# A change to a kernel

A Trainium2 kernel in raw Bass for eight cores. Each change is traced through the code before it is run; then its result is given, and at the end why.

## The inputs

From the reference program:

~~~python
kernel_name = 'mk_recurrent_d1_jaxref_r8_241f96'
_drawn_inputs = setup_inputs
def setup_inputs(seed: int=0):
    np.random.seed(seed)
    _w = jnp.asarray
    def _L0_attn_setup():
        import jax, jax.numpy as jnp
        import numpy as np
        H = 512
        D = H // 4
        key = jax.random.key(seed)
        k1, k2, k3, k4, k5 = jax.random.split(key, 5)
        x = jax.random.normal(k1, (4, 512, H), dtype=jnp.float32)
        s_in = 1.0 / np.sqrt(H)
        Wqkv = jax.random.normal(k2, (H, 3 * D), dtype=jnp.float32) * s_in
        bqkv = jax.random.normal(k3, (3 * D,), dtype=jnp.float32) * 0.01
        Wo = jax.random.normal(k4, (D, H), dtype=jnp.float32) * (1.0 / np.sqrt(D))
        bo = jax.random.normal(k5, (H,), dtype=jnp.float32) * 0.01
        return {'x': x, 'Wqkv': Wqkv, 'bqkv': bqkv, 'Wo': Wo, 'bo': bo}
    _L0_attn_in = _L0_attn_setup()
    def _L0_ffn_setup():
        import jax, jax.numpy as jnp
        import numpy as np
        H = 512
        I = 1792
        G = 128
        def dequant(q, s, g=G):
            O, In = q.shape
            return (q.reshape(O, In // g, g).astype(s.dtype) * s[:, :, None]).reshape(O, In)
        key = jax.random.key(seed)
        ks = jax.random.split(key, 7)
        x = jax.random.normal(ks[0], (2, 256, H), dtype=jnp.float32)
        def mk_qlinear(kq, ksc, out_d, in_d):
            q = jax.random.randint(kq, (out_d, in_d), -8, 8, dtype=jnp.int32)
            s = jax.random.uniform(ksc, (out_d, in_d // G), dtype=jnp.float32, minval=0.005, maxval=0.02)
            return (q, s)
        gate_q, gate_s = mk_qlinear(ks[1], ks[2], I, H)
        up_q, up_s = mk_qlinear(ks[3], ks[4], I, H)
        down_q, down_s = mk_qlinear(ks[5], ks[6], H, I)
        return {'x': x, 'gate_q': gate_q, 'gate_s': gate_s, 'up_q': up_q, 'up_s': up_s, 'down_q': down_q, 'down_s': down_s}
    _L0_ffn_in = _L0_ffn_setup()
    _d = {'L0_attn_x': _L0_attn_in['x'], 'L0_attn_Wqkv': _L0_attn_in['Wqkv'], 'L0_attn_bqkv': _L0_attn_in['bqkv'], 'L0_attn_Wo': _L0_attn_in['Wo'], 'L0_attn_bo': _L0_attn_in['bo'], 'L0_ffn_gate_q': _L0_ffn_in['gate_q'], 'L0_ffn_gate_s': _L0_ffn_in['gate_s'], 'L0_ffn_up_q': _L0_ffn_in['up_q'], 'L0_ffn_up_s': _L0_ffn_in['up_s'], 'L0_ffn_down_q': _L0_ffn_in['down_q'], 'L0_ffn_down_s': _L0_ffn_in['down_s']}
    _x0 = _d['L0_attn_x']
    _d['L0_attn_x'] = jax.random.normal(jax.random.fold_in(jax.random.key(seed), 1), (1, 2048, 512), dtype=_x0.dtype)
    del _x0
    return _d
def setup_inputs(seed=0):
    import zlib
    import numpy as np
    out = dict(_drawn_inputs(seed))
    spreads = {}
    factors = {'L0_attn_bo': 2.688}
    for name, (base, spread) in spreads.items():
        noise = np.random.default_rng([zlib.crc32(name.encode()), seed]).standard_normal(out[name].shape)
        drawn = base * np.exp(spread * noise) if base else spread * noise
        out[name] = jnp.asarray(drawn.astype(out[name].dtype))
    for name, factor in factors.items():
        out[name] = (out[name] * factor).astype(out[name].dtype)
    return out
~~~

## The kernel

This version passes the check below. Parts that the changes do not touch are left out, as marked.

~~~python
from contextlib import ExitStack
import concourse.bass as bass
from concourse import mybir
F32 = mybir.dt.float32
F16 = mybir.dt.float16
BF16 = mybir.dt.bfloat16
I32 = mybir.dt.int32
ALU = mybir.AluOpType
ACT = mybir.ActivationFunctionType
AX_X = mybir.AxisListType.X
AX_XY = mybir.AxisListType.XY
CORES = 8
P = 128
ROWS = 2048
OWN = ROWS // CORES
HID = 512
D = HID // 4
INNER = 1792
LN_EPS = 1e-5
HT = HID // P
OT = INNER // P
RT = ROWS // P
QT = OWN // P
BANK = 512
GROUPS = ((0, 2), (2, 4), (4, 8), (8, 12), (12, 16))
NG = len(GROUPS)
# ... lines 27 to 29 left out
PAIRS = OT // 2
GATE_AT = 0
UP_AT = GATE_AT + OT * HT
DOWN_AT = UP_AT + OT * HT
BO_AT = DOWN_AT + HT * OT
# ... lines 35 to 44 left out
INVERSE_BITS = float((127 + 127) << 23)
SPLITS = ((0, 0), (0, 1), (1, 0))
POOL_LAST, DVE_LAST = (0, 1), (2, 3)
P_RING = 4
S_RING = 5
PV_LAG = 4
H_RING = 3
Y_RING = 4
# ... lines 53 to 58 stand in the diff
    def down(tile):
        return [("y", tile, j) for j in range(HT)]
    steps = []
    for u in range(PAIRS):
        gu = gate_up(u)
        if u == 0:
            steps.append(gu)
        elif u == 1:
            steps.append(gu + down(0) + down(1))
# ... lines 68 to 95 stand in the diff
    return kind != "y" and tile in POOL_ADDS and at == HT - 1
def both_added(tile):
# ... lines 98 to 104 stand in the diff
        gate16 = sb("gate16", [P, HT, INNER], F16)
        up16 = sb("up16", [P, HT, INNER], F16)
        down16 = sb("down16", [P, OT, HID], F16)
        cols = sb("cols", [P, COLUMNS], F32)
        gate_col = cols[:, GATE_AT:UP_AT].rearrange("p (o g) -> p o g", g=HT)
        up_col = cols[:, UP_AT:DOWN_AT].rearrange("p (o g) -> p o g", g=HT)
        down_col = cols[:, DOWN_AT:BO_AT].rearrange("p (j t) -> p j t", t=OT)
        bo_col = cols[:, BO_AT:BQKV_AT]
        bqkv_col = cols[:, BQKV_AT:COLUMNS]
        gate_dq = sb("gate_dq", [P, OT, HT], F32)
        up_dq = sb("up_dq", [P, OT, HT], F32)
        down_dq = sb("down_dq", [P, HT, OT], F32)
# ... lines 117 to 121 left out
        ident = sb("ident", [P, P], F32)
# ... lines 123 to 132 left out
        unfit = sb("unfit", [P, 4], F32)
# ... lines 134 to 138 left out
        xnT = sb("xnT", [P, 2, HT, ROWS], F16)
        bn6 = sb("bn6", [P, RT, 6], F32)
        mean_var = sb("mean_var", [P, RT, 2], F32)
        var_eps = sb("var_eps", [P, RT], F32)
        minus_mean = sb("minus_mean", [P, RT], F32)
        minus_half = sb("minus_half", [P, RT], F32)
        x_add = sb("x_add", [P, RT], F32)
# ... lines 146 to 152 stand in the diff
        q16 = sb("q16", [P, 2, OWN], F16)
        k16 = sb("k16", [P, 2, ROWS], F16)
        v16 = sb("v16", [P, 2, RT, D + 1], F16)
        max_parts = sb("max_parts", [P, QT, NG], F32)
        max_col = sb("max_col", [P, QT], F32)
        max_less = sb("max_less", [P, QT], F32)
        neg_max = sb("neg_max", [P, OWN], F16)
        p16 = sb("p16", [P, P_RING, 2, 2, OWN], F16)
# ... lines 161 to 165 left out
        g32 = sb("g32", [P, G_RING, 2, OWN], F32)
        u32 = sb("u32", [P, G_RING, 2, OWN], F32)
        silu32 = sb("silu32", [P, 2, OWN], F32)
        h32 = sb("h32", [P, 2, 2, OWN], F32)
        h16 = sb("h16", [P, H_RING, 2, 2, OWN], F16)
        y_part = sb("y_part", [P, Y_RING, HT, OWN], F32)
        bank = [ctx.enter_context(nc.psum_tensor(f"bank{b}", [P, BANK], F32)) for b in range(8)]
        k_ps, v_ps, max_ps, q_ps = bank[2], bank[3], bank[4:6], bank[6]
# ... lines 174 to 179 stand in the diff
            rstd_ready xn_ready xn_act_ready xn_transposed xn_hi_ready xn_lo_ready q_product
            k_product v_product q32_ready k32_ready q_hi_ready q_lo_ready
# ... lines 182 to 189 stand in the diff
        def drained(item):
            if drained_by_vector(item):
                return s["dve_drained"], DVE_ITEMS.index(item) + 1
            return s["act_drained"], ACT_ITEMS.index(item) + 1
        def produced(item):
            return s["ffn_product"], FFN_ITEMS.index(item) // 2 + 1
        def ffn_out(item):
            pair, half = divmod(FFN_ITEMS.index(item), 2)
            held = ffn_ps[(pair - AHEAD) % F_RING]
            if pair < AHEAD:
                held = bank[7] if pair % 2 == 0 else bank[6] if pair < EARLY else bank[5]
            return held[:, half * OWN:(half + 1) * OWN]
        def silu_of(u):
# ... lines 203 to 208 stand in the diff
            return bank[xT_at(t)].rearrange("p (i r) -> p i r", r=P)
        def early(pair):
            return FFN_ITEMS[2 * pair:2 * pair + 2]
        def tiles_of(c):
            return range(*GROUPS[c])
        def rows_of(c):
            return slice(GROUPS[c][0] * P, GROUPS[c][1] * P)
# ... lines 216 to 219 left out
        outv = outT.rearrange("(j p) r -> p j r", p=P)
        block = ctx.enter_context(nc.Block())
        @block.sync
        def _(sp):
            xv = x.rearrange("(t p) h -> p t h", p=P)
            for c in range(NG):
                t0, t1 = GROUPS[c]
# ... lines 227 to 232 stand in the diff
            sp.wait_ge(s["out_stored"], 16 * (1 + len(DVE_LAST)))
        @block.gpsimd
        def _(pool):
            nc.gpsimd.memset(ones16[:], 1.0).then_inc(s["ones_ready"], 1)
            nc.gpsimd.memset(ones_rows[:], 1.0).then_inc(s["ones_ready"], 1)
            nc.gpsimd.memset(ident[:], 0.0).then_inc(s["ident_zeroed"], 1)
            nc.gpsimd.memset(shift_up[:], float(2 ** SHIFT_EXP)).then_inc(s["consts_ready"], 1)
# ... lines 240 to 246 left out
            nc.gpsimd.memset(ysum[:], 0.0).then_inc(s["ysum_zeroed"], 1)
# ... lines 248 to 252 left out
            def scale_w(m):
                part = slice(m * D, (m + 1) * D)
                pool.wait_ge(s["fit_ready"], 1)
                nc.gpsimd.tensor_scalar(wqkv32[:, :, part], wqkv32[:, :, part], fit[:, 0:1], 0.0,
                                        ALU.mult, ALU.add).then_inc(s["w_scaled"], 1)
            def w_lo(m, n):
# ... lines 259 to 261 left out
                nc.gpsimd.tensor_tensor(wqkv16[:, 1, :, part], wqkv32[:, :, part],
                                        wqkv16[:, 0, :, part], ALU.subtract).then_inc(s["wqv_ready"], 1)
# ... lines 264 to 290 left out
            def add_y(tile):
                js = [j for j in range(HT) if not drained_by_vector(("y", tile, j))]
                pool.wait_ge(*drained(("y", tile, js[-1])))
                if tile == 0:
                    pool.wait_ge(s["ysum_zeroed"], 1)
                else:
                    pool.wait_ge(s["y_added"], tile)
                nc.gpsimd.tensor_tensor(ysum[:, js[0]:], ysum[:, js[0]:],
                                        y_part[:, tile % Y_RING, js[0]:], ALU.add
                                        ).then_inc(s["y_added"], 1)
            def h_lo(u):
                pool.wait_ge(s["h_hi_ready"], u + 1)
                nc.gpsimd.tensor_tensor(h16[:, u % H_RING, 1], h32[:, u % 2], h16[:, u % H_RING, 0],
                                        ALU.subtract).then_inc(s["h_lo_ready"], 1)
            def add_gate_up(tile):
                for n, (kind, dst) in enumerate((("g", g32), ("u", u32))):
                    pool.wait_ge(*drained((kind, tile, HT - 1)))
                    pool.wait_ge(*drained((kind, tile, HT - 2)))
                    nc.gpsimd.tensor_tensor(dst[:, tile // 2 % G_RING, tile % 2, :],
                                            dst[:, tile // 2 % G_RING, tile % 2, :],
                                            y_part[:, tile % Y_RING, n, :], ALU.add
                                            ).then_inc(s["gu_added"], 1)
# ... lines 313 to 340 left out
            for u in range(MAIN, len(FFN_STEPS)):
                if u == MAIN:
                    add_gate_up(FIRST_Y)
                if u < PAIRS:
                    h_lo(u - 1)
# ... lines 346 to 352 stand in the diff
            pool.wait_ge(s["final_silu"], j1)
            pool.wait_ge(s["attn_stored"], j1)
            nc.gpsimd.tensor_tensor(ysum[:, j0:j1], ysum[:, j0:j1], attnT[:, j0:j1], ALU.mult
                                    ).then_inc(s["final_pool_scaled"], 1)
            pool.wait_ge(s["final_pool_scaled"], 1)
            nc.gpsimd.tensor_tensor(x_res[:, j0:j1], ysum[:, j0:j1], x_res[:, j0:j1], ALU.add
                                    ).then_inc(s["final_pool_ready"], 1)
        @block.scalar
        def _(act):
            act.dma_start(wqkv32[:], wqkv.rearrange("(i p) f -> p i f", p=P)
                          ).then_inc(s["weights_landed"], 16)
            act.dma_start(cols[:], columns).then_inc(s["scales_landed"], 16)
# ... lines 365 to 369 left out
            def w_hi(m):
                part = slice(m * D, (m + 1) * D)
                if m == 1:
                    nc.scalar.activation(wqkv16[:, 0, :, part], wqkv32[:, :, part], ACT.Copy,
                                         scale=fit[:, 0:1]).then_inc(s["w_hi_ready"], 1)
# ... lines 375 to 378 left out
            def store_q():
                act.wait_ge(s["q_product"], 1)
                args = dict(scale=qkv_unscale[:, 0:1], bias=bqkv_sc[:, 0:1])
# ... lines 382 to 385 left out
            def store_k_hi(c):
                act.wait_ge(s["k_product"], c + 1)
                nc.scalar.activation(k16[:, 0, rows_of(c)], k_ps[:, 0:width(c)], ACT.Identity,
                                     scale=qkv_unscale[:, 0:1], bias=bqkv_sc[:, 1:2]
                                     ).then_inc(s["k_hi_ready"], 1)
            def store_k32(c):
                if c >= 2:
                    act.wait_ge(s["k_lo_ready"], c - 1)
                nc.scalar.activation(k32[:, c % 2, 0:width(c)], k_ps[:, 0:width(c)], ACT.Identity,
                                     scale=qkv_unscale[:, 0:1], bias=bqkv_sc[:, 1:2]
                                     ).then_inc(s["k32_ready"], 1)
            def store_v(c):
                act.wait_ge(s["v_product"], c + 1)
                nc.scalar.activation(v16[:, 0, GROUPS[c][0]:GROUPS[c][1], 0:D],
                                     v_ps[:, 0:width(c)].rearrange("p (t d) -> p t d", d=D), ACT.Copy,
                                     scale=qkv_unscale[:, 0:1]).then_inc(s["v_hi_ready"], 1)
            def normalise(t):
                act.wait_ge(s["rstd_ready"], group_of(t) + 1)
                nc.scalar.activation(x_rows[:, t, :], x_rows[:, t, :], ACT.Identity,
                                     scale=x_mul[:, t:t + 1], bias=x_add[:, t:t + 1]
                                     ).then_inc(s["xn_act_ready"], 1)
            def drain(item):
                kind, tile, at = item
                act.wait_ge(*produced(item))
                if kind == "y":
                    if tile >= Y_RING:
                        act.wait_ge(s["y_added"], tile - Y_RING + 1)
                    if tile in POOL_ADDS:
                        act.wait_ge(s["gu_added"], both_added(tile))
                    dst, scale = y_part[:, tile % Y_RING, at, :], down_dq[:, at, tile:tile + 1]
                elif added_by_pool(item):
                    if tile >= Y_RING:
                        act.wait_ge(s["y_added"], tile - Y_RING + 1)
                    dst, scale = ((y_part[:, tile % Y_RING, 0, :], gate_dq) if kind == "g" else
                                  (y_part[:, tile % Y_RING, 1, :], up_dq))
                    scale = scale[:, tile, at:at + 1]
                else:
                    if tile // 2 >= G_RING:
                        act.wait_ge(s["h_ready"], tile // 2 - G_RING + 1)
                    dst = (g32 if kind == "g" else u32)[:, tile // 2 % G_RING, tile % 2, :]
                    scale = (gate_dq if kind == "g" else up_dq)[:, tile, at:at + 1]
# ... lines 427 to 440 left out
            def h_hi(u):
                act.wait_ge(s["h_ready"], u + 1)
                if u >= H_RING:
                    act.wait_ge(*produced(("y", 2 * (u - H_RING) + 1, HT - 1)))
                nc.scalar.activation(h16[:, u % H_RING, 0], h32[:, u % 2], ACT.Copy
                                     ).then_inc(s["h_hi_ready"], 1)
# ... lines 447 to 510 left out
            def store_attention(j):
                act.wait_ge(s["attn_product"], j + 1)
                src = (tail_ps, o_ps)[j // 2][:, (j % 2) * OWN:(j % 2 + 1) * OWN]
                nc.scalar.activation(attnT[:, j, :], src, ACT.Identity, scale=attn_unscale[:, 0:1],
                                     bias=bo_col[:, j:j + 1]).then_inc(s["attn_stored"], 1)
            u_last = PAIRS - 1
            def last_silu(b):
                act.wait_ge(*drained(("g", 2 * u_last + b, HT - 1)))
                act.wait_ge(s["h_ready"], u_last)
                nc.scalar.activation(silu_of(u_last)[:, b], g32[:, u_last % G_RING, b], ACT.Silu
                                     ).then_inc(s["silu_done"], 1)
            def last_h_hi(b):
                act.wait_ge(s["h_ready"], u_last + b + 1)
                act.wait_ge(*produced(("y", 2 * (u_last - H_RING) + 1, HT - 1)))
                nc.scalar.activation(h16[:, u_last % H_RING, 0, b], h32[:, u_last % 2, b], ACT.Copy
                                     ).then_inc(s["h_hi_ready"], 1)
            for u in range(MAIN, len(FFN_STEPS)):
                for n, item in enumerate(i for i in FFN_STEPS[u] if not drained_by_vector(i)):
                    if n == 2 and u < PAIRS:
# ... lines 530 to 552 stand in the diff
        @block.vector
        def _(dve):
            small = [0]
            def chain(op):
                small[0] += 1
                op.then_inc(s["dve_small"], 1)
                dve.wait_ge(s["dve_small"], small[0])
# ... lines 560 to 566 left out
            def moments(c):
                dve.wait_ge(s["stats_ready"], c + 1)
                for t in tiles_of(c):
                    last = nc.vector.bn_aggr(mean_var[:, t, :], bn6[:, t, :])
                last.then_inc(s["moments_ready"], 1)
# ... lines 572 to 589 left out
            def split_v(c):
                dve.wait_ge(s["v_hi_ready"], c + 1)
                t0, t1 = GROUPS[c]
                nc.vector.scalar_tensor_tensor(v16[:, 1, t0:t1, 0:D],
                                               v_ps[:, 0:width(c)].rearrange("p (t d) -> p t d", d=D),
                                               qkv_unscale[:, 0:1], v16[:, 0, t0:t1, 0:D],
                                               ALU.mult, ALU.subtract).then_inc(s["v_lo_ready"], 1)
# ... lines 597 to 602 left out
            def reduce_scores(c):
                for qt in range(QT):
                    item = c * QT + qt
                    dve.wait_ge(s["max_product"], item + 1)
                    nc.vector.reduce_max(max_parts[:, qt, c:c + 1], max_ps[item % 2][:, 0:width(c)], AX_X
                                         ).then_inc(s["max_reduced"], 1)
# ... lines 609 to 635 stand in the diff
                    dve.wait_ge(s["gu_added"], both_added(2 * u))
                if 2 * u + 1 in POOL_ADDS:
                    dve.wait_ge(s["gu_added"], both_added(2 * u + 1))
                else:
                    dve.wait_ge(*drained(("u", 2 * u + 1, HT - 1)))
                if u >= 2:
                    dve.wait_ge(s["h_lo_ready"], u - 1)
                nc.vector.tensor_tensor(h32[:, u % 2], silu_of(u), u32[:, u % G_RING], ALU.mult
                                        ).then_inc(s["h_ready"], 1)
# ... lines 645 to 663 left out
            nc.vector.reduce_max(row_max[:], turned_ps[0:4, :], AX_X).then_inc(s["row_max_ready"], 1)
# ... lines 665 to 676 left out
            powers_of_two(slice(0, 3)).then_inc(s["fit_ready"], 1)
# ... lines 678 to 720 left out
            dve.wait_ge(s["max_reduced"], NG * QT)
            nc.vector.reduce_max(max_col[:], max_parts[:], AX_X).then_inc(s["max_done"], 1)
            dve.wait_ge(s["max_done"], 1)
            nc.vector.tensor_scalar(max_less[:], max_col[:], shift_less[:, 0:1], -(2.0 ** -SHIFT_EXP),
                                    ALU.subtract, ALU.mult).then_inc(s["max_moved"], 1)
            dve.wait_ge(s["max_moved"], 1)
            for qt in range(QT):
                last = nc.vector.tensor_scalar(neg_max[:, qt * P:(qt + 1) * P], ident[:],
                                               max_less[:, qt:qt + 1], None, ALU.mult)
            last.then_inc(s["shift_ready"], 1)
            def fit_wo():
                dve.wait_ge(s["wo_absmax_spread"], 1)
                chain(nc.vector.tensor_copy(bound[:, 3:4], spread_ps[:, 0:1]))
                powers_of_two(slice(3, 4)).then_inc(s["wo_fit_ready"], 1)
                dve.wait_ge(s["wo_fit_ready"], 1)
                chain(nc.vector.tensor_scalar(unfit[:, 3:4].bitcast(I32), fit[:, 3:4].bitcast(I32), -1.0,
                                              INVERSE_BITS, ALU.mult, ALU.add))
                nc.vector.tensor_tensor(attn_unscale[:], unfit[:, 3:4], unfit[:, 1:2], ALU.mult)
            def wo_lo():
# ... lines 740 to 745 stand in the diff
            split_v(4)
            for kp in range(KP):
                if kp < 3:
                    accumulate_early(13 + kp)
                dve.wait_ge(s["p_hi_ready"], kp + 1)
                dve.wait_ge(s["exp_done"], kp + 1)
                nc.vector.tensor_tensor(p16[:, kp % P_RING, 1], scores_of(kp),
                                        p16[:, kp % P_RING, 0], ALU.subtract
                                        ).then_inc(s["p_lo_ready"], 1)
# ... lines 755 to 764 stand in the diff
                nc.vector.reciprocal(inv_sum[:], sums[:, :, D]).then_inc(s["sum_inverted"], 1)
                dve.wait_ge(s["sum_inverted"], 1)
                for qt in range(QT):
                    last = nc.vector.tensor_scalar(o_norm[:, qt, :], sums[:, qt, 0:D],
                                                   inv_sum[:, qt:qt + 1], None, ALU.mult)
                last.then_inc(s["o_scaled"], 1)
            def split_o():
                dve.wait_ge(s["o_hi_ready"], 1)
# ... lines 773 to 783 stand in the diff
                dve.wait_ge(*drained(("u", 2 * u_last + b, HT - 1)))
                dve.wait_ge(s["h_lo_ready"], u_last - 1)
                nc.vector.tensor_tensor(h32[:, u_last % 2, b], silu_of(u_last)[:, b], u32[:, u_last % G_RING, b],
                                        ALU.mult).then_inc(s["h_ready"], 1)
            def last_h_lo(b):
                dve.wait_ge(s["h_hi_ready"], u_last + b + 1)
                nc.vector.tensor_tensor(h16[:, u_last % H_RING, 1, b], h32[:, u_last % 2, b],
                                        h16[:, u_last % H_RING, 0, b], ALU.subtract
                                        ).then_inc(s["last_h_lo_ready"], 1)
            for u in range(MAIN, len(FFN_STEPS)):
                for n, item in enumerate(i for i in FFN_STEPS[u] if drained_by_vector(i)):
                    if u == MAIN and n == 5:
                        normalise_o()
                    if n == (4 if u == MAIN else 3) and u < PAIRS:
# ... lines 798 to 821 stand in the diff
            def transpose_xn(t):
                if t in ACT_NORMALISES:
                    pe.wait_ge(s["xn_act_ready"], ACT_NORMALISES.index(t) + 1)
                else:
                    pe.wait_ge(s["xn_ready"], POOL_NORMALISES.index(t) + 1)
# ... lines 827 to 829 left out
                for i in range(HT):
                    last = nc.tensor.transpose(bank[xT_at(t)][:, i * P:(i + 1) * P],
                                               x_rows[:, t, i * P:(i + 1) * P], ident[:])
                last.then_inc(s["xn_transposed"], 1)
# ... lines 834 to 842 left out
                nc.tensor.matmul(spread_ps, ones_rows[:], row_diag[:], start=True, stop=True
                                 ).then_inc(s["absmax_spread"], 1)
            def turn_wo_absmax():
                pe.wait_ge(s["max_reduced"], QT * NG)
# ... lines 847 to 854 stand in the diff
                for i in range(HT):
                    for w, a in SPLITS:
                        last = nc.tensor.matmul(out, wqkv16[:, w, i, w0:w0 + D], xnT[:, a, i, rows],
                                                start=(i == 0 and (w, a) == (0, 0)),
                                                stop=(i == HT - 1 and (w, a) == (1, 0)))
                return last
            def project_q():
                pe.wait_ge(s["wqv_ready"], 1)
                project(q_ps[:, 0:OWN], 0, slice(0, OWN)).then_inc(s["q_product"], 1)
# ... lines 864 to 870 left out
            def project_v(c, tiles):
# ... lines 872 to 876 left out
                for t in tiles:
                    n = t - GROUPS[c][0]
                    for i in range(HT):
                        for a, w in SPLITS:
                            last = nc.tensor.matmul(v_ps[:, n * D:(n + 1) * D],
# ... lines 882 to 885 left out
                if tiles[-1] == GROUPS[c][1] - 1:
                    last.then_inc(s["v_product"], 1)
            def max_scores(c):
# ... lines 889 to 892 left out
                for qt in range(QT):
                    item = c * QT + qt
                    if item >= 2:
                        pe.wait_ge(s["max_reduced"], item - 1)
# ... lines 897 to 899 left out
            def wait_for_pair(pair):
                for item in FFN_ITEMS[2 * pair:2 * pair + 2]:
                    pe.wait_ge(*drained(item))
            def ffn_product(item):
                kind, tile, at = item
                n = FFN_ITEMS.index(item)
                pair = n // 2
                if n % 2 == 0:
# ... lines 908 to 913 left out
                    elif pair == EARLY + 1:
                        pe.wait_ge(s["max_reduced"], QT * NG)
# ... lines 916 to 920 left out
                            pe.wait_ge(s["gate_rest_landed"], 16)
                            pe.wait_ge(s["up_rest_landed"], 16)
                        pe.wait_ge(s["p_lo_ready"], KP - S_RING + 1 + pair - AHEAD)
# ... lines 924 to 933 stand in the diff
                    if kind == "y":
                        w = down16[:, tile, at * P:(at + 1) * P]
                        moving = h16[:, tile // 2 % H_RING, part, tile % 2, :]
                    else:
                        w = (gate16 if kind == "g" else up16)[:, at, tile * P:(tile + 1) * P]
                        moving = xnT[:, part, at, 0:OWN]
# ... lines 940 to 945 stand in the diff
            pe.wait_ge(s["ones_ready"], 2)
            keep_busy(WARM)
            pe.wait_ge(s["ident_ready"], 1)
# ... lines 949 to 993 left out
            def scores(kp):
                if kp == 0:
                    pe.wait_ge(s["k_lo_ready"], NG)
# ... lines 997 to 999 left out
                if kp == 4:
                    pe.wait_ge(s["max_reduced"], QT * NG)
# ... lines 1002 to 1009 left out
            def subtract_maximum(kp):
# ... lines 1011 to 1013 left out
                for b in range(2):
                    last = nc.tensor.matmul(score_ps[kp % S_RING][:, b * OWN:(b + 1) * OWN], shift_up[:],
                                            neg_max[:], start=False, stop=(b == 1))
                last.then_inc(s["score_product"], 1)
            def weighted_values(kp):
                if kp == 0:
                    pe.wait_ge(s["v_ones_ready"], 2)
                    pe.wait_ge(s["v_lo_ready"], NG)
                    wait_for_pair(EARLY - 1)
                pe.wait_ge(s["p_lo_ready"], kp + 1)
                for b in range(2):
                    for qt in range(QT):
                        for n, (w, a) in enumerate(SPLITS):
                            last = nc.tensor.matmul(o_ps[:, qt * (D + 1):(qt + 1) * (D + 1)],
# ... lines 1028 to 1032 left out
                last.then_inc(s["pv_product"], 1)
            def transpose_o():
                pe.wait_ge(s["o_scaled"], 1)
                wait_for_pair(AHEAD - 2)
                for qt in range(QT):
                    last = nc.tensor.transpose(tail_ps[:, qt * P:(qt + 1) * P], o_norm[:, qt, :], ident[:])
                last.then_inc(s["o_transposed"], 1)
            def attention_out():
                pe.wait_ge(s["wo_ready"], 1)
                pe.wait_ge(s["o_lo_ready"], 1)
                for j in range(HT):
                    out = (tail_ps, o_ps)[j // 2][:, (j % 2) * OWN:(j % 2 + 1) * OWN]
                    for n, (a, b) in enumerate(SPLITS):
                        last = nc.tensor.matmul(out, wo16[:, a, j * P:(j + 1) * P], o16[:, b, :],
                                                start=(n == 0), stop=(n == 2))
                    last.then_inc(s["attn_product"], 1)
            for kp in range(3):
                scores(kp)
                early_product(10 + kp)
            for kp in range(KP):
                if kp >= 3:
# ... lines 1054 to 1059 stand in the diff
                if kp >= KP - 3:
                    early_product(EARLY + kp - (KP - 3))
                if kp == PV_LAG:
                    spread_wo_absmax()
# ... lines 1064 to 1066 left out
            for kp in range(KP - PV_LAG, KP):
# ... lines 1068 to 1070 left out
                if kp < KP - 1:
                    ffn_product(FFN_ITEMS[made])
                    ffn_product(FFN_ITEMS[made + 1])
                    made += 2
            for n, item in enumerate(FFN_ITEMS):
                if n >= made:
                    ffn_product(item)
                if n == 2 * AHEAD + 17:
# ... lines 1079 to 1084 stand in the diff
    import concourse.bacc as bacc
    from concourse.bass_utils import run_bass_kernel_spmd
    def columns(a, width):
        a = np.asarray(a).reshape(-1, P, width)
# ... lines 1089 to 1102 left out
    for core in range(CORES):
        r0 = core * OWN
        own_first = np.concatenate([x[r0:], x[:r0]])
        maps.append({"x": np.ascontiguousarray(own_first),
                     "xT": np.ascontiguousarray(x[r0:r0 + OWN].T), **shared})
# ... lines 1108 to 1115 stand in the diff
~~~

## The check

Each version is built for the chip and then run in the instruction-level simulator with its race detector on. The run must end, and the outputs must be finite and agree with the reference within bounds. A version can fail by a data race, a semaphore race, a deadlock, NaN or inf, wrong values, a read of memory that it has not written, or a refusal by the build. The simulator fills memory that was never written with NaN and refuses most reads of bytes that still belong to an earlier tile.

## Change 1, to the kernel above

~~~diff
--- before.py
+++ after.py
@@ -53,6 +53,10 @@
 G_RING = 3
 F_RING = 5
 WARM = 80
+WHOLE_FROM = 8
+WHOLE = OT - WHOLE_FROM
+DOWN_EXP = 10
+DOWN_BITS = float((127 + DOWN_EXP + 127) << 23)
 def ffn_items():
     def gate_up(u):
         return [(kind, 2 * u + b, g) for b in range(2) for g in range(HT) for kind in "gu"]
@@ -68,28 +72,22 @@
         elif u == 2:
             steps.append(gu)
         else:
-            ys = down(2 * u - 4) + down(2 * u - 3)
-            if u < PAIRS - 1:
-                steps.append([item for n in range(HT) for item in gu[4 * n:4 * n + 4] + ys[2 * n:2 * n + 2]])
-            else:
-                steps.append(gu[:4] + ys[:2] + gu[4:8] + ys[2:4] + gu[8:] + ys[4:])
-    steps.append(down(OT - 4) + down(OT - 3))
-    last = down(OT - 2) + down(OT - 1)
-    last.sort(key=lambda item: item[2] // 2)
-    steps.append(last)
+            ys = [item for tile in (2 * u - 4, 2 * u - 3) if tile < WHOLE_FROM for item in down(tile)]
+            steps.append([item for n in range(HT) for item in gu[4 * n:4 * n + 4] + ys[2 * n:2 * n + 2]])
     return steps
 FFN_STEPS = ffn_items()
 FFN_ITEMS = [item for step in FFN_STEPS for item in step]
-APART_Y = (9, 10, 11, 12)
 FIRST_Y = 4
 EARLY = FIRST_Y * HT
 POOL_ADDS = (0, 1, 2, 4, 5)
 AHEAD = EARLY + HT
 MAIN = 2
+SCALE_AT = {MAIN: (2, 7), MAIN + 1: (5, 10), MAIN + 2: (5,)}
+SCALE_ORDER = [(u, n) for u in SCALE_AT for n in SCALE_AT[u]]
 def drained_by_vector(item):
     kind, tile, at = item
     if kind == "y":
-        return tile == OT - 1 or (tile in APART_Y and at < 2)
+        return False
     return 0 < at < (HT - 1 if tile in POOL_ADDS else HT)
 def added_by_pool(item):
     kind, tile, at = item
@@ -98,7 +96,7 @@
     return 2 * POOL_ADDS.index(tile) + 2
 DVE_ITEMS = [i for i in FFN_ITEMS if drained_by_vector(i)]
 ACT_ITEMS = [i for i in FFN_ITEMS if not drained_by_vector(i)]
-def build(nc, x, xT, wqkv, wo, columns, gate_q, up_q, down_q, outT):
+def build(nc, x, xT, wqkv, wo, columns, gate_q, up_q, down_q, down_rows, outT):
     with ExitStack() as ctx:
         def sb(name, shape, dt, scope=ctx):
             return scope.enter_context(nc.sbuf_tensor(name, shape, dt))
@@ -146,7 +144,15 @@
         x_mul = sb("x_mul", [P, RT], F32)
         attnT = sb("attnT", [P, HT, OWN], F32)
         ysum = sb("ysum", [P, HT, OWN], F32)
-        ysum_apart = sb("ysum_apart", [P, 2, OWN], F32)
+        down_max = sb("down_max", [P, HT], F32)
+        down_fit = sb("down_fit", [P, HT], F32)
+        down_unfit = sb("down_unfit", [P, HT], F32)
+        y_scale = sb("y_scale", [P, HT], F32)
+        down_sc = sb("down_sc", [P, WHOLE, HT], F32)
+        rows_hi = sb("rows_hi", [WHOLE * HT, P], BF16)
+        rows_lo = sb("rows_lo", [WHOLE * HT, P], F16)
+        down_hi = sb("down_hi", [P, WHOLE, HID], BF16)
+        down_lo = sb("down_lo", [P, WHOLE, HID], F16)
         x_res = sb("x_res", [P, HT, OWN], F32)
         q32 = sb("q32", [P, OWN], F32)
         k32 = sb("k32", [P, 2, BANK], F32)
@@ -174,6 +180,7 @@
         score_ps, o_ps, tail_ps = bank[0:S_RING], bank[6], bank[7]
         turned_ps, spread_ps = bank[5][:, 0:P], bank[5][:, P:P + 4]
         ffn_ps, silu_ps = (bank[3], bank[4], bank[0], bank[1], bank[2]), bank[5]
+        y_ps, rows_ps, last_ps = bank[6:8], bank[5][0:WHOLE * HT, 2 * P:3 * P], bank[4]
         names = """weights_landed wo_landed scales_landed residual_landed gate_landed up_landed gate_rest_landed up_rest_landed
             down_landed out_stored ident_zeroed ident_ready ones_ready v_ones_ready consts_ready absmax_ready absmax_turned row_max_ready row_diag_ready absmax_spread wo_absmax_ready wo_absmax_turned wo_max_ready wo_absmax_spread fit_ready wo_fit_ready w_scaled w_hi_ready wk_ready wqv_ready
             wo_hi_ready wo_ready qkv_scales_ready scales_ready stats_ready moments_ready var_ready mul_ready half_ready
@@ -182,8 +189,8 @@
             k_hi_ready k_lo_ready v_hi_ready v_lo_ready max_product max_reduced max_done max_moved
             shift_ready score_product exp_done p_hi_ready p_lo_ready pv_product
             sum_inverted o_scaled o_transposed o_hi_ready o_lo_ready
-            attn_product attn_stored last_h_lo_ready dve_small ysum_zeroed ffn_product dve_drained act_drained
-            gu_added y_joined silu_done h_ready h_hi_ready h_lo_ready y_added final_silu final_scaled
+            attn_product attn_stored last_h_lo_ready down_scaled down_turned rows_hi_ready rows_lo_ready rows_hi_stored rows_lo_stored down_hi_landed down_lo_landed down_lo_made down_hi_made whole_product y_done y_joined dve_small ysum_zeroed ffn_product dve_drained act_drained
+            gu_added silu_done h_ready h_hi_ready h_lo_ready y_added final_silu final_scaled
             final_ready final_pool_scaled final_pool_ready""".split()
         s = {n: ctx.enter_context(nc.semaphore(n)) for n in names}
         x_landed = [ctx.enter_context(nc.semaphore(f"x_landed_{c}")) for c in range(NG)]
@@ -203,6 +210,8 @@
             return silu_ps.rearrange("p (b r) -> p b r", r=OWN) if u else silu32[:]
         def scores_of(kp):
             return score_ps[kp % S_RING].rearrange("p (k q) -> p k q", q=OWN)
+        def last_silu_at(j):
+            return ysum[:, j, :] if j in POOL_LAST else last_ps[:, (j % 2) * OWN:(j % 2 + 1) * OWN]
         def xT_at(t):
             return (0, 1, 7)[t % 3] if t < GROUPS[3][0] else t % 2
         def xT_ps(t):
@@ -227,6 +236,18 @@
                 sp.dma_start(x_rows[:, t0:t1, :], xv[:, t0:t1, :]).then_inc(x_landed[c], 16)
             sp.dma_start(wo32[:], wo).then_inc(s["wo_landed"], 16)
             sp.dma_start(x_res[:], xT.rearrange("(j p) r -> p j r", p=P)).then_inc(s["residual_landed"], 16)
+            sp.wait_ge(s["rows_hi_ready"], 1)
+            sp.dma_start(down_rows[0].bitcast(BF16), rows_hi[:]).then_inc(s["rows_hi_stored"], 16)
+            sp.wait_ge(s["rows_lo_ready"], 1)
+            sp.dma_start(down_rows[1], rows_lo[:]).then_inc(s["rows_lo_stored"], 16)
+            sp.wait_ge(s["rows_hi_stored"], 16)
+            sp.dma_start(down_hi[:].rearrange("p t h -> p (t h)"),
+                         down_rows[0].bitcast(BF16).rearrange("k p -> (k p)").partition_broadcast(P)
+                         ).then_inc(s["down_hi_landed"], 16)
+            sp.wait_ge(s["rows_lo_stored"], 16)
+            sp.dma_start(down_lo[:].rearrange("p t h -> p (t h)"),
+                         down_rows[1].rearrange("k p -> (k p)").partition_broadcast(P)
+                         ).then_inc(s["down_lo_landed"], 16)
             for n, j in enumerate(DVE_LAST):
                 sp.wait_ge(s["final_ready"], n + 1)
                 sp.dma_start(outv[:, j, :], x_res[:, j, :]).then_inc(s["out_stored"], 16)
@@ -346,7 +367,7 @@
                 if u == MAIN:
                     add_gate_up(FIRST_Y + 1)
                 for tile in (2 * u - 4, 2 * u - 3):
-                    if u > MAIN and not drained_by_vector(("y", tile, HT - 1)):
+                    if u > MAIN and tile < WHOLE_FROM:
                         add_y(tile)
             pool.wait_ge(s["residual_landed"], 16)
             j0, j1 = POOL_LAST[0], POOL_LAST[-1] + 1
@@ -530,23 +551,18 @@
                         silu(u - 1)
                     if n == 6 and u < PAIRS:
                         h_hi(u - 1)
-                    if n == 8 and u == u_last:
-                        last_silu(0)
-                    if n == 2 and u == u_last + 1:
-                        last_h_hi(1)
+                    if n % 3 == 1 and u == MAIN + 2:
+                        store_attention(n // 3)
                     drain(item)
                 if u == MAIN:
                     o_hi()
-                if u == u_last:
-                    last_h_hi(0)
-                    last_silu(1)
-                if u == u_last + 1:
-                    for j in range(HT - 1):
-                        store_attention(j)
-            store_attention(HT - 1)
+            h_hi(u_last - 1)
+            for b in range(2):
+                last_silu(b)
+                last_h_hi(b)
             for j in range(HT):
-                act.wait_ge(*drained(("y", OT - 1, j)))
-                nc.scalar.activation(ysum[:, j, :], ysum[:, j, :], ACT.Silu).then_inc(s["final_silu"], 1)
+                act.wait_ge(s["y_joined"], j + 1)
+                nc.scalar.activation(last_silu_at(j), ysum[:, j, :], ACT.Silu).then_inc(s["final_silu"], 1)
             j0, j1 = POOL_LAST[0], POOL_LAST[-1] + 1
             act.wait_ge(s["final_pool_ready"], 1)
             act.dma_start(outv[:, j0:j1, :], x_res[:, j0:j1, :]).then_inc(s["out_stored"], 16)
@@ -609,27 +625,42 @@
             def accumulate(item):
                 kind, tile, at = item
                 dve.wait_ge(*produced(item))
-                if kind == "y":
-                    scale = down_dq[:, at, tile:tile + 1]
-                    if tile in APART_Y and at < 2:
-                        dst = ysum_apart[:, at, :]
-                        if tile == APART_Y[0]:
-                            nc.vector.tensor_scalar(dst, ffn_out(item), scale, None, ALU.mult
-                                                    ).then_inc(s["dve_drained"], 1)
-                            return
-                        dve.wait_ge(*drained(("y", APART_Y[APART_Y.index(tile) - 1], at)))
-                    else:
-                        dst = ysum[:, at, :]
-                        if at < 2:
-                            dve.wait_ge(s["y_joined"], 1)
-                        else:
-                            dve.wait_ge(s["y_added"], tile)
-                else:
-                    dve.wait_ge(*drained((kind, tile, at - 1)))
-                    dst = (g32 if kind == "g" else u32)[:, tile // 2 % G_RING, tile % 2, :]
-                    scale = (gate_dq if kind == "g" else up_dq)[:, tile, at:at + 1]
+                dve.wait_ge(*drained((kind, tile, at - 1)))
+                dst = (g32 if kind == "g" else u32)[:, tile // 2 % G_RING, tile % 2, :]
+                scale = (gate_dq if kind == "g" else up_dq)[:, tile, at:at + 1]
                 nc.vector.scalar_tensor_tensor(dst, ffn_out(item), scale, dst, ALU.mult, ALU.add
                                                ).then_inc(s["dve_drained"], 1)
+            def scale_down():
+                chain(nc.vector.reduce_max(down_max[:], down_col, AX_X, apply_absolute_value=True))
+                chain(nc.vector.tensor_scalar(down_max[:], down_max[:], 2.0 ** -60, None, ALU.max))
+                chain(nc.vector.tensor_scalar(down_fit[:].bitcast(I32), down_max[:].bitcast(I32),
+                                              0x7F800000, None, ALU.bitwise_and))
+                chain(nc.vector.tensor_scalar(down_fit[:].bitcast(I32), down_fit[:].bitcast(I32), -1.0,
+                                              DOWN_BITS, ALU.mult, ALU.add))
+                for j in range(HT):
+                    last = nc.vector.tensor_scalar(down_sc[:, :, j], down_col[:, j, WHOLE_FROM:],
+                                                   down_fit[:, j:j + 1], None, ALU.mult)
+                last.then_inc(s["down_scaled"], 1)
+                chain(nc.vector.tensor_scalar(down_unfit[:].bitcast(I32), down_fit[:].bitcast(I32), -1.0,
+                                              INVERSE_BITS, ALU.mult, ALU.add))
+                nc.vector.tensor_scalar(y_scale[:], down_unfit[:], unfit[:, 2:3], None, ALU.mult)
+            def split_rows():
+                dve.wait_ge(s["down_turned"], 1)
+                nc.vector.tensor_copy(rows_hi[:], rows_ps).then_inc(s["rows_hi_ready"], 1)
+                dve.wait_ge(s["rows_hi_ready"], 1)
+                nc.vector.tensor_tensor(rows_lo[:], rows_ps, rows_hi[:], ALU.subtract
+                                        ).then_inc(s["rows_lo_ready"], 1)
+            def scale_whole(tile):
+                n = tile - WHOLE_FROM
+                if n == 0:
+                    dve.wait_ge(s["down_landed"], 16)
+                    dve.wait_ge(s["down_hi_landed"], 16)
+                    dve.wait_ge(s["down_lo_landed"], 16)
+                nc.vector.tensor_tensor(down_lo[:, n, :], down16[:, tile, :], down_lo[:, n, :], ALU.mult
+                                        ).then_inc(s["down_lo_made"], 1)
+                dve.wait_ge(s["down_lo_made"], n + 1)
+                nc.vector.tensor_tensor(down16[:, tile, :], down16[:, tile, :], down_hi[:, n, :], ALU.mult
+                                        ).then_inc(s["down_hi_made"], 1)
             def make_h(u):
                 dve.wait_ge(s["silu_done"], u + 1)
                 if 2 * u in POOL_ADDS:
@@ -740,6 +771,7 @@
                 dve.wait_ge(s["wo_hi_ready"], 1)
                 nc.vector.scalar_tensor_tensor(wo16[:, 1, :], wo32[:], fit[:, 3:4], wo16[:, 0, :],
                                                ALU.mult, ALU.subtract).then_inc(s["wo_ready"], 1)
+            scale_down()
             accumulate_early(9)
             accumulate_early(10)
             make_h(0)
@@ -755,10 +787,14 @@
                 if kp == 0:
                     dve.wait_ge(s["wo_absmax_turned"], 1)
                     nc.vector.reduce_max(wo_max[:], turned_ps[0:1, :], AX_X).then_inc(s["wo_max_ready"], 1)
+                if kp == 1:
+                    split_rows()
                 if kp == 3:
                     fit_wo()
                 if kp == 6:
                     wo_lo()
+                if kp == 7:
+                    scale_whole(WHOLE_FROM)
             def normalise_o():
                 sums = o_ps[:, 0:QT * (D + 1)].rearrange("p (q e) -> p q e", e=D + 1)
                 dve.wait_ge(s["pv_product"], KP)
@@ -773,11 +809,12 @@
                 nc.vector.scalar_tensor_tensor(o16[:, 1, :], tail_ps[:, 0:OWN], bqkv_sc[:, 2:3],
                                                o16[:, 0, :], ALU.add, ALU.subtract
                                                ).then_inc(s["o_lo_ready"], 1)
-            def join_y():
-                dve.wait_ge(s["y_added"], APART_Y[0])
-                dve.wait_ge(*drained(("y", APART_Y[-1], 1)))
-                nc.vector.tensor_tensor(ysum[:, 0:2], ysum[:, 0:2], ysum_apart[:], ALU.add
-                                        ).then_inc(s["y_joined"], 1)
+            def join_y(j):
+                dve.wait_ge(s["y_added"], WHOLE_FROM)
+                dve.wait_ge(s["y_done"], j // 2 + 1)
+                nc.vector.scalar_tensor_tensor(ysum[:, j, :], y_ps[j // 2][:, (j % 2) * OWN:(j % 2 + 1) * OWN],
+                                               y_scale[:, j:j + 1], ysum[:, j, :], ALU.mult, ALU.add
+                                               ).then_inc(s["y_joined"], 1)
             u_last = PAIRS - 1
             def make_last_h(b):
                 dve.wait_ge(s["silu_done"], u_last + b + 1)
@@ -798,24 +835,24 @@
                         make_h(u - 1)
                     if u == MAIN + 1 and n == 0:
                         split_o()
-                    if u == u_last and n == 9:
+                    if u == u_last and n == 8:
                         make_last_h(0)
-                    if u == u_last + 1 and n == 2:
-                        last_h_lo(1)
                     accumulate(item)
-                    if item == ("y", APART_Y[-1], 1):
-                        join_y()
-                if u == u_last:
-                    last_h_lo(0)
-                    make_last_h(1)
+                    if n in SCALE_AT.get(u, ()):
+                        scale_whole(SCALE_ORDER.index((u, n)) + WHOLE_FROM + 1)
+            last_h_lo(0)
+            make_last_h(1)
+            last_h_lo(1)
+            for j in range(HT):
+                join_y(j)
             for n, j in enumerate(DVE_LAST):
                 dve.wait_ge(s["final_silu"], j + 1)
                 dve.wait_ge(s["attn_stored"], j + 1)
-                nc.vector.tensor_tensor(ysum[:, j, :], ysum[:, j, :], attnT[:, j, :], ALU.mult
+                nc.vector.tensor_tensor(last_silu_at(j), last_silu_at(j), attnT[:, j, :], ALU.mult
                                         ).then_inc(s["final_scaled"], 1)
                 dve.wait_ge(s["residual_landed"], 16)
                 dve.wait_ge(s["final_scaled"], n + 1)
-                nc.vector.tensor_tensor(x_res[:, j, :], ysum[:, j, :], x_res[:, j, :], ALU.add
+                nc.vector.tensor_tensor(x_res[:, j, :], last_silu_at(j), x_res[:, j, :], ALU.add
                                         ).then_inc(s["final_ready"], 1)
         @block.tensor
         def _(pe):
@@ -847,8 +884,14 @@
                 pe.wait_ge(s["wo_absmax_ready"], 1)
                 nc.tensor.transpose(turned_ps[0:1, :], absmax[:, 4:5], ident[:]
                                     ).then_inc(s["wo_absmax_turned"], 1)
+            def turn_down():
+                pe.wait_ge(s["down_scaled"], 1)
+                pe.wait_ge(s["max_reduced"], QT * NG)
+                nc.tensor.transpose(rows_ps, down_sc[:].rearrange("p t j -> p (t j)"), ident[:]
+                                    ).then_inc(s["down_turned"], 1)
             def spread_wo_absmax():
                 pe.wait_ge(s["wo_max_ready"], 1)
+                pe.wait_ge(s["rows_lo_ready"], 1)
                 nc.tensor.matmul(spread_ps[:, 0:1], ones_rows[0:1, :], wo_max[:], start=True, stop=True
                                  ).then_inc(s["wo_absmax_spread"], 1)
             def project(out, w0, rows):
@@ -924,10 +967,7 @@
                     else:
                         wait_for_pair(pair - F_RING)
                 if kind == "y":
-                    if tile // 2 == PAIRS - 1:
-                        pe.wait_ge(s["last_h_lo_ready"], tile % 2 + 1)
-                    else:
-                        pe.wait_ge(s["h_lo_ready"], tile // 2 + 1)
+                    pe.wait_ge(s["h_lo_ready"], tile // 2 + 1)
                     if tile == 0 and at == 0:
                         pe.wait_ge(s["down_landed"], 16)
                 for part in range(2):
@@ -940,6 +980,25 @@
                     last = nc.tensor.matmul(ffn_out(item), w, moving, start=(part == 0), stop=(part == 1))
                 if n % 2:
                     last.then_inc(s["ffn_product"], 1)
+            def whole_down(tile, j):
+                if tile == WHOLE_FROM and j == 0:
+                    pe.wait_ge(s["attn_stored"], HT)
+                if j == 0:
+                    if tile // 2 == PAIRS - 1:
+                        pe.wait_ge(s["last_h_lo_ready"], tile % 2 + 1)
+                    else:
+                        pe.wait_ge(s["h_lo_ready"], tile // 2 + 1)
+                    pe.wait_ge(s["down_hi_made"], tile - WHOLE_FROM + 1)
+                columns = slice(j * P, (j + 1) * P)
+                parts = ((down16[:, tile, columns], 0), (down16[:, tile, columns], 1),
+                         (down_lo[:, tile - WHOLE_FROM, columns], 0))
+                for n, (w, a) in enumerate(parts):
+                    last = nc.tensor.matmul(y_ps[j // 2][:, (j % 2) * OWN:(j % 2 + 1) * OWN], w,
+                                            h16[:, tile // 2 % H_RING, a, tile % 2, :],
+                                            start=(tile == WHOLE_FROM and j % 2 == 0 and n == 0),
+                                            stop=(tile == OT - 1 and j % 2 == 1 and n == 2))
+                if tile == OT - 1 and j % 2 == 1:
+                    last.then_inc(s["y_done"], 1)
             def early_product(pair):
                 for item in early(pair):
                     ffn_product(item)
@@ -1054,6 +1113,7 @@
                     scores(kp)
                 subtract_maximum(kp)
                 if kp == 0:
+                    turn_down()
                     turn_wo_absmax()
                 if kp < 3:
                     early_product(13 + kp)
@@ -1079,6 +1139,16 @@
                     transpose_o()
                 if n == 2 * AHEAD + 27:
                     attention_out()
+                left = len(FFN_ITEMS) - 1 - n
+                if left < 16 and n % 2:
+                    whole_down(WHOLE_FROM + 1 - left // 8, HT - 1 - left // 2 % HT)
+            for tile in range(WHOLE_FROM + 2, OT - 2):
+                for j in range(HT):
+                    whole_down(tile, j)
+            for half in range(2):
+                for tile in (OT - 2, OT - 1):
+                    for j in (2 * half, 2 * half + 1):
+                        whole_down(tile, j)
 def kernel(L0_attn_x, L0_attn_Wqkv, L0_attn_bqkv, L0_attn_Wo, L0_attn_bo, L0_ffn_gate_q,
            L0_ffn_gate_s, L0_ffn_up_q, L0_ffn_up_s, L0_ffn_down_q, L0_ffn_down_s):
     import numpy as np
@@ -1108,8 +1178,9 @@
     nc = bacc.Bacc("TRN2", target_bir_lowering=False, num_devices=CORES)
     args = [nc.dram_tensor(name, a.shape, mybir.dt.from_np(a.dtype), kind="ExternalInput").ap()
             for name, a in maps[0].items()]
+    down_rows = nc.dram_tensor("down_rows", (2, WHOLE * HT, P), F16, kind="Internal").ap()
     out = nc.dram_tensor("outT", (HID, OWN), F32, kind="ExternalOutput").ap()
-    build(nc, *args, out)
+    build(nc, *args, down_rows, out)
     result = run_bass_kernel_spmd(nc, maps, core_ids=list(range(CORES)))
     rows = [np.asarray(result.results[core]["outT"]).T for core in range(CORES)]
     return np.concatenate(rows)[None]
~~~

### Trace

1. Inventory, in diff order.
- Constants: WHOLE_FROM=8, WHOLE=6, DOWN_EXP, DOWN_BITS.
- Item list: y items only for tiles 0 to 7; the two closing steps are gone. APART_Y is removed, no y item goes to DVE, SCALE_AT/SCALE_ORDER are new.
- SBUF: ysum_apart goes; nine down_*/rows_*/y_scale tensors come.
- PSUM: y_ps = banks 6,7; rows_ps = bank 5, columns 256:384; last_ps = bank 4. Semaphores are added.
- last_silu_at(j): ysum for j 0,1; bank 4 halves for j 2,3.
- SP: two stores to DRAM down_rows and two broadcast loads.
- Pool: add_y for tiles below 8.
- ACT: store_attention in step 4, new ending, final silu through last_silu_at.
- DVE: scale_down, split_rows, scale_whole, join_y(j), new ending.
- PE: turn_down, an extra wait in spread_wo_absmax, whole_down and its loops.
- Host: internal DRAM tensor.

2. Item counts. Steps hold 16, 24, 16, 24, 24, 24, 16 = 144 items, 72 pairs. Steps number 7 = PAIRS. AHEAD=20 is pairs 0..19 (items 0..39), so MAIN=2 starts at item 40. Gate and up at one `at` form a pair, y (0,1) and (2,3) form pairs, so each bank is drained by one engine.

3. Interleaved whole_down. left = 143-n, n odd, below 16: n=129 gives left 14, tile 8, j=3-7%4=0; n=135 gives left 8, tile 8, j=3; n=137 gives tile 9, j=0; n=143 gives tile 9, j=3. Then tiles 10, 11, then halves of 12 and 13. All 24 (tile,j) are issued once. `y_done` reaches 1 after (13,1) and 2 after (13,3).

4. Accumulation flags. Start occurs at (8,0) for bank 6 and (8,2) for bank 7. Does (8,1), without start, add to stale data? The Trainium skill's PSUM page says first_mm clears the bits of the whole bank, so (8,1) overwrites. No later start touches these banks.

5. Banks 6,7 before that. attention_out writes them and ACT reads them; `pe.wait_ge(s["attn_stored"], HT)` guards (8,0). ACT step 4 has 4 gate/up items and 8 y items, n=0..11; n%3==1 gives n=1,4,7,10, hence j=0..3. Could ACT read bank 7 for j=0 while PE writes j=1? The drain at n=0 waits for a product at item 80 or later, issued after attention_out at n=67. Ordered.

6. h ring. Tiles 8,9 sit in slot 1, 10,11 in slot 2, 12,13 in slot 0. last_h_hi waits for product y(7,3), the last reader of slot 0. h_hi(5) would be at n==6, but step 6 has only four ACT items; `h_hi(u_last - 1)` after the loop supplies it. silu(5) still lies at n==2. Pool's h_lo(5) at u=6 waits for h_hi_ready 6, which comes.

7. Deadlock at the ending? DVE step 6 has 12 items. make_h(5) at n=3 needs silu_done 6. make_last_h(0) at n=8 needs silu_done 7, i.e. last_silu(0), which follows ACT's drains of tile 13 at 0 (pair 68), h_hi(5), and `drained(("g", 12, 3))` (n=4). Pair 68 is issued after whole_down(8,*), needing down_hi_made 1 from kp==7 and h_lo_ready 5. No cycle. last_silu(1) waits for g(13,3), n=10, after make_last_h(0): bank 5 is not shared in time there. Then last_h_hi(0), last_silu(1), make_last_h(1), last_h_hi(1), last_h_lo(1) follow in turn.

8. scale_whole order. SCALE_ORDER has 5 entries, tiles 9..13, plus tile 8 at kp==7. DVE item counts: step 2 tiles 4,5 have 8 (indices 2 and 7 exist), steps 3 and 4 have 12 (5,10 and 5). All six tiles are made. down_lo is made first from the raw down16, `dve.wait_ge(s["down_lo_made"], n + 1)` orders the in-place rewrite, and PE waits for down_hi_made. No y item reads tiles 8 and up.

9. Values. For a scale near 0.02 the exponent is 121, so down_fit bits are (264-121)<<23 = 143<<23, i.e. 2^16, inside int32; every term is a multiple of 2^23. down_sc lies below 2048, times 8 is 16384, inside fp16. bf16 has 8 significant bits, times |q| up to 7 fits 11. y_scale is the inverse times unfit[2]; that unfit[2] belongs to h is decided by left-out lines. Row k = t*4+j flattens to t*512+j*128+p, which matches down_hi[p,t,h].

10. Rows path. down_scaled, transpose (kp 0, after all max_reduced), split_rows (DVE kp 1), SP stores, semaphores at 16, then loads. The DMA page asks for such a completion wait between the write and the dependent read; both exist. In bank 5 the next PE write, spread_wo_absmax, waits rows_lo_ready. That is met before DVE's kp 3 wait on the spread, so no cycle. SP has no other load behind these waits.

11. y sums. Pool's y_added reaches 8; join_y waits for `WHOLE_FROM` = 8. Bank 6 is read after y_done 1 while PE writes bank 7, separate banks.

12. Space. Added 12,960 B per partition, removed 2,048 B. With x_rows, weights and constants in left-out lines the total cannot be formed; it is large, so some risk remains.

13. Final silu. ACT: `act.wait_ge(s["y_joined"], j + 1)` then writes last_silu_at(j). Bank 4's last FFN user is pair 71 ((71-20)%5=1), drained by DVE before join_y, so the first write at j=2 is ordered. For j=2 ACT writes bank 4 columns 0:256 and final_silu becomes 3. For j=3 ACT needs y_joined 4, already given by join_y(3), and writes bank 4 columns 256:512.
DVE, after join_y(3), passes `dve.wait_ge(s["final_silu"], j + 1)` with j=2, value 3, and reads and writes bank 4 columns 0:256. Is anything between the DVE multiply for j=2 and the ACT write for j=3? ACT waits on nothing later from DVE; DVE waits only for 3, not 4. attn_stored was full long before. So ACT's fourth silu runs just as DVE starts its multiply, both in bank 4, all partitions. The PSUM page says any two engines on one bank × quadrant at once collide, disjoint columns included. Before the change these were ysum columns in SBUF, where disjoint bytes sufficed.

14. Operand legality there: one PSUM tensor input per DVE instruction, fp32 output to PSUM. Legal.

15. Weighing. The item lists, rings, scaling and waits hold. The fault met is the unordered ACT write and DVE read/write in bank 4 at the end, and their timing makes an overlap nearly inevitable. A space refusal is a lesser possibility. The forecast is a PSUM bank conflict, reported as a data race.

Verdict before the run: it fails with a data race (chance of passing: 30 in 100).

### Result

The version failed with a data race.

~~~text
PsumBankConflict: PSUM bank conflict (core 0): DVE READ(bank4) and the earlier Activation WRITE(bank4) both use PSUM bank 4, partitions 0-31, and nothing orders them: the earlier instruction is Activation instruction #156 and engine DVE is only synchronized with Activation instructions through #155.
Prior Instruction I-611 : ACT Activation wait:S[y_joined]>=4 out=[dt.float32@bank4_set+256:[[512, 128], [1, 256]]] in=[dt.float32@ysum_set+768:[[1024, 128], [1, 256]], 0, 1, 0] func=ActivationFunctionType.Silu  update:S[final_silu]++1
Current Instruction I-1139 : DVE TensorTensor wait:S[attn_stored]>=3 out=[dt.float32@bank4_set:[[512, 128], [1, 256]]] in=[dt.float32@bank4_set:[[512, 128], [1, 256]], dt.float32@attnT_set+512:[[1024, 128], [1, 256]]] op=AluOpType.mult  update:S[final_scaled]++1
~~~

## Trying a fix

Step 13 found this fault. Activation #156 is the silu for j=3, I-611 on bank4+256, released by y_joined 4. DVE I-1139 is the j=2 multiply, synchronized only through #155 by final_silu 3. Columns 2 and 3 need separate banks; bank 3 is also drained.

~~~diff
--- before.py
+++ after.py
@@ -181,5 +181,5 @@
         turned_ps, spread_ps = bank[5][:, 0:P], bank[5][:, P:P + 4]
         ffn_ps, silu_ps = (bank[3], bank[4], bank[0], bank[1], bank[2]), bank[5]
-        y_ps, rows_ps, last_ps = bank[6:8], bank[5][0:WHOLE * HT, 2 * P:3 * P], bank[4]
+        y_ps, rows_ps, last_ps = bank[6:8], bank[5][0:WHOLE * HT, 2 * P:3 * P], bank[3:5]
         names = """weights_landed wo_landed scales_landed residual_landed gate_landed up_landed gate_rest_landed up_rest_landed
             down_landed out_stored ident_zeroed ident_ready ones_ready v_ones_ready consts_ready absmax_ready absmax_turned row_max_ready row_diag_ready absmax_spread wo_absmax_ready wo_absmax_turned wo_max_ready wo_absmax_spread fit_ready wo_fit_ready w_scaled w_hi_ready wk_ready wqv_ready
@@ -212,5 +212,5 @@
             return score_ps[kp % S_RING].rearrange("p (k q) -> p k q", q=OWN)
         def last_silu_at(j):
-            return ysum[:, j, :] if j in POOL_LAST else last_ps[:, (j % 2) * OWN:(j % 2 + 1) * OWN]
+            return ysum[:, j, :] if j in POOL_LAST else last_ps[j % 2][:, 0:OWN]
         def xT_at(t):
             return (0, 1, 7)[t % 3] if t < GROUPS[3][0] else t % 2
~~~

The silu for j=2 now uses bank 3 and that for j=3 bank 4, so the fourth silu shares no bank with the DVE multiply or add for j=2. The last products there, pairs 70 and 71, are both drained by DVE before join_y, so y_joined orders the reuse. No space or wait is added. What remains is a wrong value hidden until now, since unfit[2] rests on left-out lines. Chance of passing: 90 in 100.

The patched version passed the check.

The run confirms that separate banks clear the conflict and that nothing else fails the check; the patched version was not run on a chip. The patch cures the fault: the j=2 and j=3 results no longer share a bank, and ACT's fourth Silu may still overlap DVE's work on j=2. No wait or space is added, and no part of the change is given up. The try's "need separate banks" is too strict: a DVE wait for `final_silu` 4 before the j=2 multiply would also order the pair, since ACT's fourth Silu waits only for `y_joined` 4, which DVE has given by then. The forecast's doubt over `unfit[2]` rested on left-out lines; the passing values settle it.

## Why change 1 failed

The rule that decides the case comes from the Trainium skill's PSUM page: two engines on one bank and quadrant at once collide, disjoint columns included. Before the change all four final Silu results lay in SBUF, where a semaphore count per column was enough. A chip would be harmed too if the accesses overlap: the page gives `PSUM_COLLISION`, wrong reads and mostly dropped writes.

The trace in hindsight. Step 13 decided it, with the right pair, semaphore values and columns.

Step 10 is false in "the next PE write, spread_wo_absmax": at kp 0 `turn_wo_absmax()` follows `turn_down()` and writes `turned_ps`, also in bank 5. DVE's `dve.wait_ge(s["wo_absmax_turned"], 1)` at kp 0 precedes `split_rows`, so that place is ordered.

Step 9 is false in "|q| up to 7": the draw is -8 to 7, so the magnitude reaches 8, a power of two, which costs no extra bit.

Step 9's `unfit[2]` and step 12's space rested on left-out lines. The first run settles the space doubt, since the version was built; the pass of the patched version settles the values. "Nearly inevitable" in step 15 was a guess; the detector needs only missing order.

To carry over. When results move from SBUF into two halves of one PSUM bank, check that the producer's write of the second half is ordered against the consumer's access to the first, since per-item semaphores that suffice for disjoint SBUF bytes do not suffice within a bank and quadrant.
